# A change to a kernel

A Trainium2 kernel in Tile. Each change is traced through the code before it is run; then its result is given, and at the end why.

## The inputs

From the reference program:

~~~python
kernel_name = 'mk_conv_seq_d4_conv_nchw128_f8d26d'
~~~

The reference program's inputs, by name, type and shape:

~~~text
x: float32 [2, 128, 64, 64]
L0_conv_gn_w: float32 [128]
L0_conv_gn_b: float32 [128]
L0_conv_w_qkv: float32 [384, 128]
L0_conv_b_qkv: float32 [384]
L0_conv_w_proj: float32 [128, 128]
L0_conv_b_proj: float32 [128]
L1_conv_cv1_w: float32 [64, 128, 3, 3]
L1_conv_cv1_g: float32 [64]
L1_conv_cv1_b: float32 [64]
L1_conv_conv0_w: float32 [128, 64, 9, 9]
L1_conv_conv0_g: float32 [128]
L1_conv_conv0_b: float32 [128]
L1_conv_offx_w: float32 [18, 64, 3, 3]
L1_conv_offx_b: float32 [18]
L1_conv_offx_g: float32 [18]
L1_conv_offx_beta: float32 [18]
L1_conv_dscx_w: float32 [128, 64, 9]
L1_conv_dscx_b: float32 [128]
L1_conv_gnx_g: float32 [128]
L1_conv_gnx_b: float32 [128]
L1_conv_offy_w: float32 [18, 64, 3, 3]
L1_conv_offy_b: float32 [18]
L1_conv_offy_g: float32 [18]
L1_conv_offy_beta: float32 [18]
L1_conv_dscy_w: float32 [128, 64, 9]
L1_conv_dscy_b: float32 [128]
L1_conv_gny_g: float32 [128]
L1_conv_gny_b: float32 [128]
L1_conv_fuse_w: float32 [128, 384, 1, 1]
L1_conv_fuse_g: float32 [128]
L1_conv_fuse_b: float32 [128]
L2_conv_w1: float32 [128, 128, 3, 3]
L2_conv_b1: float32 [128]
L2_conv_w2: float32 [128, 128, 3, 3]
L2_conv_b2: float32 [128]
L3_conv_ln_w: float32 [128]
L3_conv_ln_b: float32 [128]
L3_conv_W_in: float32 [512, 128]
L3_conv_conv_w: float32 [256, 1, 4]
L3_conv_conv_b: float32 [256]
L3_conv_W_xp: float32 [40, 256]
L3_conv_W_dt: float32 [256, 8]
L3_conv_b_dt: float32 [256]
L3_conv_A_log: float32 [256, 16]
L3_conv_Dp: float32 [256]
L3_conv_W_out: float32 [128, 256]
L3_conv_W_fuse: float32 [128, 512]
L3_conv_b_fuse: float32 [128]
~~~

## The kernel

This version passes the check below. Parts that the changes do not touch are left out, as marked.

~~~python
from contextlib import ExitStack
import numpy as np
import concourse.bass as bass
import concourse.tile as tile
from concourse import mybir
from concourse.masks import make_identity
from concourse._compat import with_exitstack
F32 = mybir.dt.float32
F16 = mybir.dt.float16
BF16 = mybir.dt.bfloat16
F32R = mybir.dt.float32r
I32 = mybir.dt.int32
# ... lines 13 to 15 left out
PSUM = bass.MemoryType.PSUM
P = 128
NB = 2
HW = 64
L = HW * HW
BLK = 512
NBLK = L // BLK
RB = BLK // HW
NH = 4
CH = P // NH
# ... lines 26 to 42 left out
def interior(g, b, r0=0, rows=HW):
    return g.xa[:, b, 1 + r0 : 1 + r0 + rows, 1 : 1 + HW]
def columns(g, b, w0, n):
    return g.xa[:, b, 1 : 1 + HW, 1 + w0 : 1 + w0 + n].rearrange("p h w -> p w h")
def img(t):
    return t.rearrange("p (r w) -> p r w", w=HW)
# ... lines 49 to 51 left out
def group_affine(g, sm, ps_tile, mv, grp, gamma, beta, eps, unbias):
# ... lines 53 to 62 left out
    nc.scalar.activation(sd, ps_tile[:, 1:2], AF.Sqrt, bias=eps, scale=unbias)
# ... lines 64 to 74 left out
def layer0(g, I):
    nc, tc = g.nc, g.tc
    with ExitStack() as ctx:
# ... lines 78 to 92 left out
        with ExitStack() as pctx:
# ... lines 94 to 104 left out
            top = pw.tile([P, NB, 2, NBLK], F32, name="top")
            cs = pw.tile([P, NBLK, 2, BLK], F32, name="cs")
# ... lines 107 to 124 left out
            def group_norm(b):
                st = sm.tile([P, NBLK, 6], F32, name="st")
                for k in range(NBLK):
# ... lines 128 to 133 left out
                for k in range(NBLK):
                    x = img(q4[b][:, k * BLK : (k + 1) * BLK])
                    nc.scalar.activation(interior(g, b, k * RB, RB), x, AF.Identity, bias=sh, scale=sc)
            def rotated(b, k, j):
                n1 = ("bq", "bk")[j]
                pq = psq.tile([P, 2, BLK], F32, name="pq")
                for i in range(2):
                    nc.tensor.matmul(pq[:, i, :], wqk[:, 2 * j + i, :], interior(g, b, k * RB, RB), start=True, stop=True)
# ... lines 142 to 151 left out
            def values(b, k):
                pv = psg.tile([P, BLK], F32, name="pm")
                for r in range(RB):
                    half = slice(64 * (r % 2), 64 * (r % 2) + 64)
                    nc.tensor.matmul(
                        pv[half, r // 2 * P : (r // 2 + 1) * P], g.xa[:, b, 1 + k * RB + r, 1 : 1 + HW], wv,
# ... lines 158 to 166 left out
            with tc.manual_schedule():
                due = []
                group_norm(0)
                for n in range(NB * NBLK):
                    b, k = divmod(n, NBLK)
# ... lines 172 to 179 left out
                    if n == NBLK + 2:
# ... lines 181 to 215 left out
def attend(g, v3, wpt, bo, qd, kd, q4, k4):
# ... lines 217 to 219 left out
    with ExitStack() as ctx:
# ... lines 221 to 226 left out
        def scores(group):
# ... lines 228 to 236 left out
            nc.scalar.activation(e[:, :n, :], ps[:, :n, :], AF.Exp)
# ... lines 238 to 264 left out
        def project(b, qb):
            pp = pss.tile([P, GR, BLK], F32, name="ps")
            nc.tensor.matmul(pp[:, 0, :], wpt, att[b][:, qb * BLK : (qb + 1) * BLK], start=True, stop=True)
            xv = interior(g, b, qb * RB, RB)
            nc.vector.scalar_tensor_tensor(xv, img(pp[:, 0, :]), bo, xv, ALU.add, ALU.add)
        units = [
            (b, h, qb, kb) for b in range(NB) for h in range(NH) for qb in range(NBLK) for kb in range(NS)
        ]
        held, done = [], []
        for u in range(0, len(units), 4):
            if done and u % NS == 4 * 7:
                project(*done.pop(0))
# ... lines 277 to 286 left out
        for x in done:
            project(*x)
def attend_any(g, v3, wp3, bo, qd, kd, q4):
    nc, tc = g.nc, g.tc
    NS = L // P
    with ExitStack() as ctx:
        big = ctx.enter_context(tc.tile_pool(name="l0big", bufs=1))
        sm = ctx.enter_context(tc.tile_pool(name="l0sm", bufs=2))
        at = ctx.enter_context(tc.tile_pool(name="l0at", bufs=2))
# ... lines 296 to 300 left out
        for b in range(NB):
# ... lines 302 to 331 left out
            for qt in range(NS):
                aT = sm.tile([96, NH, P], F32, name="aT")
                for h in range(NH):
                    s16, nm, e16 = scores(qt, h)
                    nc.scalar.activation(e16, s16, AF.Exp, bias=nm)
# ... lines 337 to 353 left out
                xv = interior(g, b, qt * 2, 2)
                nc.vector.scalar_tensor_tensor(xv, img(pp), bo, xv, ALU.add, ALU.add)
# ... lines 356 to 377 left out
def stem_and_wide(g, I, hz, fw):
# ... lines 379 to 384 left out
    with ExitStack() as ctx:
# ... lines 386 to 398 left out
        for b in range(NB):
            nc.sync.dma_start(g.xs[b].rearrange("c (h w) -> c h w", w=HW), interior(g, b))
# ... lines 401 to 419 left out
        def stem(k):
            r0 = k * RB
            pc = ps.tile([P, BLK], F32, name="m")
            for t in range(9):
                dy, dx = divmod(t, 3)
                for b in range(NB):
                    nc.tensor.matmul(
                        pc[64 * b : 64 * b + 64, :], cw[:, t, :],
                        g.xa[:, b, r0 + dy : r0 + dy + RB, dx : dx + HW],
                        start=(t == 0), stop=(t == 8),
                    )
            nc.scalar.activation(
                hz[:, KC + r0 : KC + r0 + RB, KC : KC + HW], img(pc), AF.Gelu,
                bias=vec(g, "cv1_b"), scale=vec(g, "cv1_g"),
            )
        def combine(k, x, r0, r1):
            base = k * (HW - CR)
            for q in range(NQ):
# ... lines 438 to 444 left out
                elif x == 3:
# ... lines 446 to 465 left out
        def fuse(k, b, c, t):
            pf = ps.tile([P, BLK], F32, name="m")
            nc.tensor.matmul(pf, fw[:, 0, :], t, start=True, stop=True)
            xv = interior(g, b, k * RP, RP)[:, :, c : c + 4 * NF - 3 : 4]
# ... lines 470 to 474 left out
        with tc.manual_schedule():
            for k in range(NBLK):
# ... lines 477 to 479 left out
                if k * RB < CR:
                    combine(0, 1, k * RB, min((k + 1) * RB, CR))
# ... lines 482 to 486 left out
            for k in range(HW // RP):
                for x in (1, 2, 3, 4, 0, 5):
# ... lines 489 to 495 left out
                    for b in range(NB):
# ... lines 497 to 499 left out
                        elif x == 3:
                            nc.scalar.copy(p, m[b])
                        elif x == 2:
                            nc.vector.tensor_sub(d, s, m[b])
                            nc.vector.tensor_add(s, s, m[b])
                        elif x == 4:
# ... lines 506 to 512 left out
                        elif x == 0:
# ... lines 514 to 518 left out
                    for _, _, _, t in ready:
                        nc.scalar.activation(t, t, AF.Silu, bias=vec(g, "conv0_b"), scale=vec(g, "conv0_g"))
# ... lines 521 to 524 left out
def offsets(g, I, hz, pos):
    nc, tc = g.nc, g.tc
    with ExitStack() as ctx:
# ... lines 528 to 534 left out
        grid = a.tile([P, NBLK // 2, BLK], F32, name="grid")
# ... lines 536 to 543 left out
        def conv(k):
            pc = ps.tile([P, BLK], F32, name="pc")
            for t in range(9):
                dy, dx = divmod(t, 3)
                x0 = KC - 1 + dx
                for e in range(2):
                    y0 = (k + e) * RB + KC - 1 + dy
                    nc.tensor.matmul(
                        pc[64 * e : 64 * e + 64, :], ow[:, t, :], hz[:, y0 : y0 + RB, x0 : x0 + HW],
# ... lines 553 to 555 left out
        def place(k, pc):
            th = sm.tile([P, BLK], F32, name="th")
            nc.scalar.activation(th, pc, AF.Tanh, bias=ob, scale=ov[:, 0:1])
# ... lines 559 to 564 left out
            for e in range(2):
                r0 = (k + e) * RB
                for di in range(2):
                    out = img(yt[32 * di : 32 * di + 32])
                    if di == 0:
                        out = out.rearrange("p w h -> p h w")
                    src = img(y0[64 * e + 32 * di : 64 * e + 32 * di + 32])
                    eng = nc.gpsimd if e else nc.vector
                    eng.tensor_scalar(out[:, r0 : r0 + RB, :], src, 0.0, HW - 1.0, ALU.max, ALU.min)
        with tc.manual_schedule():
            last = None
            for k in range(0, NBLK, 2):
# ... lines 577 to 583 left out
def snakes(g, ctx, hz, pos, dsc, dsw, grp, fw):
# ... lines 585 to 594 left out
    psb = ctx.enter_context(tc.tile_pool(name="l1psb", bufs=2, space=PSUM))
# ... lines 596 to 602 left out
    sf = sm.tile([P, NB, NBLK, 6], F32, name="st2", bufs=1)
    def transposed(di, n):
        if di > 1 or n >= HW // CN:
            return
        pt = psb.tile([P, BLK], F32, name="pb")
# ... lines 608 to 627 left out
    def hat(di, m):
        if di < 2:
            v = hats[di, m].rearrange("p x t i h -> p (x t i h)")
            nc.scalar.activation(v, v, AF.Abs, bias=vec(g, "npixel"))
# ... lines 632 to 661 left out
    def convolve(di, j, st):
        acc = [psa.tile([P, RB, HW], F32, name=f"acd{b}") for b in range(NB)]
        for b in range(NB):
            half = slice(64 * b, 64 * b + 64)
            u0 = KC + j * RB
            src = (
                hz[half, KC : KC + HW, u0 : u0 + RB].rearrange("p h w -> p w h") if di == 0
                else hz[half, u0 : u0 + RB, KC : KC + HW]
            )
            nc.tensor.matmul(acc[b], dsc[half, di, :], src, start=True, stop=False)
        for b in range(NB):
            jobs = []
            for t in range(NT):
                i = 0
                while i < RB:
                    slot = (j * RB + i + t) % RING
                    n = min(RB - i, RING - slot)
# ... lines 679 to 686 left out
            nc.scalar.activation(o, flat(acc[b]), AF.Identity, bias=vec(g, f"dsc{'xy'[di]}_b"))
            nc.vector.bn_stats(st[:, b, j, :], o)
    def affine(di, st):
# ... lines 690 to 693 left out
        pg = psb.tile([P, BLK], F32, name="pb")
# ... lines 695 to 702 left out
        nc.scalar.activation(rs, pg[:, NB : 2 * NB], AF.Sqrt, bias=g.eps5)
# ... lines 704 to 708 left out
    def share(di, b, j, c):
        v = {}
        def silu():
            v["o"] = om.tile([P, BLK], F32, name="osil2")
            src = oraw[:, b, j * BLK : (j + 1) * BLK]
            nc.scalar.activation(v["o"], src, AF.Silu, bias=c[1][:, b : b + 1], scale=c[0][:, b : b + 1])
            v["p"] = psb.tile([P, BLK], F32, name="pb")
            nc.tensor.matmul(v["p"], fw[:, 1 + di, :], v["o"], start=True, stop=True)
        def add():
            v["f"] = columns(g, b, j * RB, RB) if di == 0 else interior(g, b, j * RB, RB)
            nc.vector.tensor_add(v["f"], v["f"], img(v["p"]))
            if di == 1:
                nc.scalar.activation(v["f"], v["f"], AF.Silu, bias=vec(g, "fuse_b"), scale=vec(g, "fuse_g"))
        def stats():
            if di == 1:
                nc.vector.bn_stats(sf[:, b, j, :], v["f"].rearrange("p r w -> p r w"))
                if j == NBLK - 1:
# ... lines 726 to 732 left out
    with tc.manual_schedule():
# ... lines 734 to 738 left out
        for n in range(2 * NCH):
            di, m = divmod(n, NCH)
            if m == 0:
                st = sm.tile([P, NB, NBLK, 6], F32, name="st1")
# ... lines 743 to 751 left out
            if n == NCH:
                c = affine(0, st0)
                later = in_turn([share(0, b, j, c) for j in range(NBLK) for b in range(NB)])
# ... lines 755 to 759 left out
        later = in_turn([share(1, b, j, c) for b in range(NB) for j in range(NBLK)])
# ... lines 761 to 771 left out
def gate(g, b, r0, rows, e, xr, dst, view, eng):
    nc = g.nc
    nc.sync.dma_start(xr, g.xs[b][:, r0 * HW : (r0 + rows) * HW])
    fu = interior(g, b, r0, rows)
    nc.scalar.activation(img(e), fu, AF.Square, bias=g.stat[:, b, 0:1])
    nc.scalar.activation(e, e, AF.Sigmoid, bias=g.half, scale=g.stat[:, b, 1:2])
    nc.vector.tensor_mul(img(e), img(e), fu)
    eng.tensor_add(dst, view(xr), view(e))
def quad_weights(g, u, raw, scale):
# ... lines 781 to 785 left out
    nc.vector.tensor_scalar(u[:, :, 1:3, :], u[:, :, 1:3, :], -scale / 6.0, None, ALU.mult)
# ... lines 787 to 789 left out
    nc.vector.tensor_scalar(u[:, :, 3:5, :], u[:, :, 3:5, :], scale / 24.0, None, ALU.mult)
    nc.vector.tensor_scalar(u[:, :, 0, :], g0, 0.25 * scale, None, ALU.mult)
    nc.vector.tensor_scalar(u[:, :, 5, :], g2, scale, None, ALU.mult)
def layer2(g, I):
# ... lines 794 to 799 left out
    with ExitStack() as ctx:
# ... lines 801 to 852 left out
        def gated(b, k):
            r0, r1 = (0, 17, 33, 49, 64)[k : k + 2]
            n = r1 - r0
            dst = first[b][:, :, r0:r1, 0:NQ]
            if g.gates:
                t = wk.tile([P, 2, 17 * HW], F32, name="gt")
                gate(g, b, r0, n, t[:, 0, : n * HW], t[:, 1, : n * HW], dst, by_column, nc.gpsimd if b else nc.vector)
            else:
                nc.vector.tensor_copy(dst, interior(g, b, r0, n).rearrange("p r (i c) -> p c r i", c=4))
            places = [v[0][b][:, x, 1 + r0 : 1 + r1, :] for x in (0, 5)]
            combine(v[0][b], r0, first[b], r0, n, differences(first[b], r0, n, places))
        def settle(b):
            nc.scalar.copy(image[b], first[b])
        def block(step, j, b, k):
            m = {}
            for x in (1, 2, 3, 4, 0, 5):
                m[x] = ps.tile([P, BLK], F32, name="m")
                for dy in range(3):
                    r0 = k * RP + dy
                    nc.tensor.matmul(
                        m[x], weights[j][:, dy, x, :], v[j][b][:, x, r0 : r0 + RP, :].rearrange("p r i -> p (r i)"),
                        start=(dy == 0), stop=(dy == 2),
                    )
            s, p = (wk.tile([P, BLK], F32, name=f"m{i}", bufs=2) for i in range(2))
            d, q = (wk.tile([P, BLK], F32, name=f"t{i}") for i in (3, 4))
            nc.scalar.activation(s, m[1], AF.Identity, bias=vec(g, "b1") if j == 0 else b23)
            nc.scalar.copy(p, m[3])
            nc.vector.tensor_sub(d, s, m[2])
            nc.vector.tensor_add(s, s, m[2])
            nc.vector.tensor_sub(q, p, m[4])
            nc.vector.tensor_add(p, p, m[4])
            t = mid[k % 2]
            y = [t[:, c, :, 0:NQ] for c in range(4)]
            stt = nc.vector.scalar_tensor_tensor
            stt(y[1], rows_of(q), 2.0, rows_of(d), ALU.mult, ALU.add)
            stt(y[2], rows_of(p), 4.0, rows_of(s), ALU.mult, ALU.add)
            stt(d, q, 8.0, d, ALU.mult, ALU.add)
            nc.vector.tensor_add(s, s, p)
            nc.vector.tensor_add(y[0], rows_of(s), rows_of(m[0]))
            nc.vector.tensor_add(y[3], rows_of(d), rows_of(m[5]))
            xv = image[b][:, :, k * RP : (k + 1) * RP, 0:NQ]
            if j == 0:
                nc.scalar.activation(inner(t), inner(t), AF.Relu)
                where = (v[1][b], k * RP, t, 0, RP)
            elif step < 2:
                nc.vector.tensor_add(xv, xv, inner(t))
                where = (v[0][b], k * RP, image[b], k * RP, RP)
            else:
                nc.vector.tensor_add(inner(t), inner(t), xv)
                if k == NK - 1:
                    for n in range(NK):
                        out = interior(g, b, n * RP, RP).rearrange("p r (i c) -> p c r i", c=4)
                        nc.scalar.activation(out, inner(mid[n]), AF.Relu)
                where = None
            if due:
                combine(*due.pop())
            if where:
                due.append((*where, differences(*where[2:])))
        due = []
        with tc.manual_schedule():
            for b in range(NB):
                nc.gpsimd.memset(first[b][:, :, :, NQ:], 0.0)
                for e in (0, HP - 1):
                    nc.gpsimd.memset(v[0][b][:, :, e, :], 0.0)
            nc.gpsimd.memset(mid[0][:, :, :, NQ:], 0.0)
            for k in range(4):
                gated(0, k)
            settle(0)
            quad_weights(g, u2, raw.rearrange("p (y x o) -> p y x o", y=3, x=3), 1.0 / 3.0)
            nc.gpsimd.memset(mid[1][:, :, :, NQ:], 0.0)
            for step in range(3):
                for j in range(2):
                    for b in range(NB):
                        if step == 0 and j == 0:
                            for e in (0, HP - 1):
                                nc.gpsimd.memset(v[1][b][:, :, e, :], 0.0)
                        for k in range(NK):
                            block(step, j, b, k)
                            if step == j == b == 0:
                                gated(1, 2 * k)
                                gated(1, 2 * k + 1)
                        if step == j == b == 0:
                            settle(1)
# ... lines 936 to 942 stand in the diff
    with ExitStack() as ctx:
        a = ctx.enter_context(tc.tile_pool(name="l3a", bufs=1))
        dr = ctx.enter_context(tc.tile_pool(name="l3dr", bufs=2, space=bass.MemoryType.DRAM))
        psd = ctx.enter_context(tc.tile_pool(name="l3psd", bufs=3, space=PSUM))
        psb = ctx.enter_context(tc.tile_pool(name="l3psb", bufs=2, space=PSUM))
        psy = ctx.enter_context(tc.tile_pool(name="l3psy", bufs=1, space=PSUM))
        psm = ctx.enter_context(tc.tile_pool(name="l3psm", bufs=2, space=PSUM))
        winz = a.tile([P, 2, P], F32, name="winz")
        nc.sync.dma_start(winz, I["winzT"])
        wxp = a.tile([P, 2, 72], F32, name="wxp")
        nc.sync.dma_start(wxp, I["wxpT"])
        wdt = a.tile([72, P], F32, name="wdt")
        for hf in range(2):
            nc.sync.dma_start(wdt[32 + 32 * hf : 40 + 32 * hf], I["wdtT"][:, hf])
        am = a.tile([P, 2, 4, NNG], F32, name="am")
        nc.sync.dma_start(am, I["alog4"])
        onesm = a.tile([P, P], F32, name="onesm")
        nc.vector.memset(onesm, 1.0 / P)
        mt = a.tile([P, 2, 4, P], F32, name="mt")
        wcs = a.tile([P, 2, 4, P], F32, name="wcs")
        with ExitStack() as sctx:
            st = sctx.enter_context(tc.tile_pool(name="l3st", bufs=1))
            wout = st.tile([P, 2, P], F32, name="wout")
            nc.sync.dma_start(wout, I["wout"])
            wfu = st.tile([P, 4, P], F32, name="wfu")
            nc.sync.dma_start(wfu, I["wfuseT"])
            for hf in range(2):
                pw = psb.tile([P, BLK], F32, name="pbc")
                nc.tensor.matmul(pw, wout[:, hf, :], wfu.rearrange("p d o -> p (d o)"), start=True, stop=True)
                nc.vector.tensor_copy(mt[:, hf].rearrange("p d o -> p (d o)"), pw)
            winx = st.tile([P, 2, P], F32, name="winx")
            nc.sync.dma_start(winx, I["winX"])
            for hf in range(2):
                pw = psb.tile([P, BLK], F32, name="pbc")
                for s in range(4):
                    ws = st.tile([P, P], F32, name="ws", bufs=2)
                    nc.vector.tensor_scalar(ws, winx[:, hf, :], vec(g, f"cw{hf}_{3 - s}"), None, ALU.mult)
                    nc.tensor.transpose(pw[:, s * P : (s + 1) * P], ws, g.ident)
                nc.vector.tensor_copy(wcs[:, hf].rearrange("p s o -> p (s o)"), pw)
        d4 = ctx.enter_context(tc.tile_pool(name="l3d4", bufs=2))
        wk = ctx.enter_context(tc.tile_pool(name="l3wk", bufs=4))
        up = ctx.enter_context(tc.tile_pool(name="l3u", bufs=2))
        ck = ctx.enter_context(tc.tile_pool(name="l3ck", bufs=2))
        sel = a.tile([4 * N_STATE, 2 * NNG, NJ, 32], F32R, name="sel")
        for p0 in (0, 32):
            nc.vector.tensor_copy(
                sel[p0 : p0 + 32].rearrange("p n j c -> p (n j) c"),
                g.ident[p0 : p0 + 32, p0 : p0 + 32].unsqueeze(2).to_broadcast([32, 32, 32]),
            )
        less = a.tile([2 * N_STATE, 32], F32R, name="less")
        nc.vector.tensor_scalar(less, g.ident[0:32, 0:32], -1.0, None, ALU.mult)
        fold = a.tile([P, 32], F32, name="fold")
        for j in range(NJ):
            nc.vector.tensor_copy(fold[32 * j : 32 * j + 32], g.ident[32 * j : 32 * j + 32, 32 * j : 32 * j + 32])
        ddp = a.tile([P, 2, P], F32, name="ddp")
        for hf in range(2):
            nc.vector.tensor_scalar(ddp[:, hf, :], g.ident, vec(g, f"dp_{hf}"), None, ALU.mult)
        hl = a.tile([P, 2, NNG, 4, 1], F32, name="hl")
# ... lines 1001 to 1025 stand in the diff
        def by_column(k):
            return xt[:, HC : HC + L].rearrange("p (w h) -> p h w", h=HW)[:, k * RB : (k + 1) * RB, :]
        def ln_store(b, k):
            nc.scalar.activation(
                by_column(k) if b else by_row(k), img(N[k, "xc"]), AF.Identity, bias=vec(g, "ln_b"), scale=vec(g, "ln_w")
            )
        def turn(b, k):
            if b:
                nc.scalar.copy(by_row(k), by_column(k))
            else:
                nc.scalar.copy(by_column(k), by_row(k))
        dirs = (
            ((0, False, False), (2, True, False), (3, True, True), (1, False, True)),
            ((2, True, False), (3, True, True), (0, False, False), (1, False, True)),
        )
        blocks = [
            (b, nd, c)
            for b in range(NB)
            for nd in range(4)
            for c in (range(NBLK - 1, -1, -1) if dirs[b][nd][2] else range(NBLK))
        ]
        NBK = len(blocks)
        def reverse(i):
            b, nd, _ = blocks[i]
            return dirs[b][nd][2]
        S = {}
        def window(blk, shift):
            b, nd, c = blk
            f0 = c * BLK - shift
            if dirs[b][nd][1]:
                return xt[:, HC + f0 : HC + f0 + BLK]
            return flat(xn)[:, HB * HW + f0 : HB * HW + f0 + BLK]
        def conv(i, hf):
            blk = blocks[i]
            sgn = -1 if dirs[blk[0]][blk[1]][2] else 1
            pu = S[i]["pu", hf] = psm.tile([P, BLK], F32, name="pm3")
            for s in range(4):
                nc.tensor.matmul(pu, wcs[:, hf, s, :], window(blk, sgn * s), start=(s == 0), stop=(s == 3))
        def conv_silu(i):
            u = S[i]["u"] = up.tile([P, 2, BLK], F32, name="u")
            for hf in range(2):
                nc.scalar.activation(u[:, hf, :], S[i].pop(("pu", hf)), AF.Silu, bias=vec(g, f"cb_{hf}"))
            nc.scalar.preload_act_table_set("natural_log_exp_and_others")
        def zproj(i):
            S[i]["pz"] = []
            for hf in range(2):
                pz = psm.tile([P, BLK], F32, name="pm3")
                nc.tensor.matmul(pz, winz[:, hf, :], window(blocks[i], 0), start=True, stop=True)
                S[i]["pz"].append(pz)
        def zproj_silu(i):
            z = S[i]["z"] = up.tile([P, 2, BLK], F32, name="z")
            for hf, pz in enumerate(S[i].pop("pz")):
                nc.scalar.activation(z[:, hf, :], pz, AF.Silu)
            nc.scalar.preload_act_table_set("natural_log_exp_and_others")
        def xproj(i):
            S[i]["px"] = px = psm.tile([P, BLK], F32, name="pm3")
            for hf in range(2):
                nc.tensor.matmul(px[:72, :], wxp[:, hf, :], S[i]["u"][:, hf, :], start=(hf == 0), stop=(hf == 1))
        def xproj_copy(i):
            px = S[i].pop("px")
            S[i]["xd"] = ck.tile([72, BLK], F32, name="xd", bufs=1)
            nc.scalar.copy(S[i]["xd"], px[:72, :])
            bc = S[i]["bc"] = ck.tile([4 * N_STATE, BLK], F32R, name="bc")
            nc.scalar.copy(bc[0:32], px[0:32, :])
        def bc_store(i):
            S[i]["bx"] = dr.tile([2 * N_STATE, BLK], F32, name="bx")
            nc.sync.dma_start(S[i]["bx"], S[i]["xd"][: 2 * N_STATE])
        def xproj_rest(i):
            pl = S[i]["pl"] = psm.tile([P, BLK], F32, name="pm3")
            for hf in range(2):
                nc.tensor.matmul(pl[:32, :], wxp[:, hf, 0:32], S[i]["u"][:, hf, :], start=(hf == 0), stop=False)
            nc.tensor.matmul(pl[:32, :], less, S[i]["bc"][0:32], start=False, stop=True)
        def rest_copy(i):
            nc.scalar.copy(S[i]["bc"][32:64], S[i].pop("pl")[0:32, :])
        def delta(i, hf):
            pdt = S[i]["pdt", hf] = psm.tile([P, BLK], F32, name="pm3")
            r = slice(32 + 32 * hf, 40 + 32 * hf)
            nc.tensor.matmul(pdt, wdt[r], S[i]["xd"][r], start=True, stop=True)
        def softplus(i, hf):
            pdt = S[i].pop(("pdt", hf))
            dd = S[i]["dd", hf] = ck.tile([P, 2, BLK], F32, name="dd")
            nc.scalar.activation(dd[:, 1, :], pdt, AF.Abs, bias=vec(g, f"bdt_{hf}"))
            nc.scalar.activation(dd[:, 0, :], pdt, AF.Relu, bias=vec(g, f"bdt_{hf}"))
            nc.scalar.activation(dd[:, 1, :], dd[:, 1, :], AF.Exp, scale=-1.0)
            nc.scalar.activation(dd[:, 1, :], dd[:, 1, :], AF.Ln, bias=g.one)
        def sum_parts(i, hf):
            ps = S[i]["dt", hf] = psm.tile([P, BLK], F32, name="pm3")
# ... lines 1113 to 1127 left out
            for x in range(2):
                src = dx[:, x, :].rearrange("(q c) t -> c q t", c=32)
                for j in range(NJ):
                    nc.sync.dma_start(dd4[32 * j : 32 * j + 32, x], src)
            s_["d4", hf] = dd4
        def weights(k):
            i, hf, ng = groups[k]
            pb = psb.tile([P, BLK], F32, name="pbc")
            nc.tensor.matmul(pb, sel[:, ng].rearrange("p j c -> p (j c)"), S[i]["bc"], start=True, stop=True)
            G[k] = {"pb": pb}
        def copies(i, x, ng):
            if x == "b" and ND[0][ng] == ND[1][ng] == 4:
                return
            t = S[i][x, ng] = ck.tile([P, BLK], F32, name=f"{x}4_{ng}", bufs=1)
            r0 = NJ * ng + (N_STATE if x == "c" else 0)
            for j in range(NJ):
                nc.sync.dma_start(t[32 * j : 32 * j + 32], S[i]["bx"][r0 + j].partition_broadcast(32))
        def db_dve(k):
            i, hf, ng = groups[k]
            x, n = G[k], ND[hf][ng]
            x["db"] = wk.tile([P, 4, BLK], F32, name="db")
            nc.vector.tensor_tensor(
                x["db"][:, :n, :], x.pop("pb").unsqueeze(1).to_broadcast([P, n, BLK]), S[i]["d4", hf][:, 1, :n, :], ALU.mult
            )
        def db_pool(k):
            i, hf, ng = groups[k]
            x, n = G[k], ND[hf][ng]
            if n == 4:
                return
            nc.gpsimd.tensor_tensor(
                x["db"][:, n:, :], S[i]["b", ng].unsqueeze(1).to_broadcast([P, 4 - n, BLK]), S[i]["d4", hf][:, 1, n:, :], ALU.mult
            )
        def expo(k, q):
            i, hf, ng = groups[k]
            da = psd.tile([P, BLK], F32, name="da")
            nc.scalar.activation(da, S[i]["d4", hf][:, 0, q, :], AF.Exp, scale=am[:, hf, q, ng : ng + 1])
            G[k]["da", q] = da
        def scan(k, q):
            i, hf, ng = groups[k]
            d0, d1 = G[k].pop(("da", q)), G[k]["db"][:, q, :]
            if reverse(i):
                d0, d1 = d0[:, ::-1], d1[:, ::-1]
            first = i % NBLK == 0
            nc.vector.tensor_tensor_scan(d1, d0, d1, 0.0 if first else hl[:, hf, ng, q, :], ALU.mult, ALU.add)
        def keep(k):
            i, hf, ng = groups[k]
            last = 0 if reverse(i) else BLK - 1
            nc.scalar.copy(hl[:, hf, ng], G[k]["db"][:, :, last : last + 1])
        def cmul(k):
            i, hf, ng = groups[k]
            v = G[k]["db"]
            nc.gpsimd.tensor_mul(v, v, S[i]["c", ng].unsqueeze(1).to_broadcast([P, 4, BLK]))
        def sums(k):
            i, hf, ng = groups[k]
            if ng == 0:
                py = S[i]["y", hf] = psy.tile([P, BLK], F32, name="py")
                nc.tensor.matmul(py, ddp[:, hf, :], S[i]["u"][:, hf, :], start=True, stop=False)
            for q in range(4):
                nc.tensor.matmul(
                    S[i]["y", hf][32 * q : 32 * q + 32, :], fold, G[k]["db"][:, q, :],
                    start=False, stop=(ng == NNG - 1),
                )
            del G[k]
        def gate(i, hf):
            s_ = S[i]
            gt = s_["gt", hf] = ck.tile([P, BLK], F32, name="gt")
            nc.vector.tensor_tensor(gt, s_.pop(("y", hf)), s_["z"][:, hf, :], ALU.mult)
        def project(i):
            b, nd, c = blocks[i]
            s_ = S[i]
            pf = s_["pf"] = psm.tile([P, BLK], F32, name="pm3")
            s_["xv"] = columns(g, b, c * RB, RB) if dirs[b][nd][1] else interior(g, b, c * RB, RB)
            nc.tensor.matmul(img(pf), g.ident, s_["xv"], start=True, stop=False)
            for hf in range(2):
                nc.tensor.matmul(pf, mt[:, hf, dirs[b][nd][0], :], s_["gt", hf], start=False, stop=(hf == 1))
        def finish(i):
            b, nd, c = blocks[i]
            s_ = S.pop(i)
            if nd == 0:
                nc.scalar.activation(s_["xv"], img(s_["pf"]), AF.Identity, bias=vec(g, "b_fuse"))
# ... lines 1208 to 1214 stand in the diff
        G = {}
        def begin(i):
            if i < NBK:
                S[i] = {}
                conv(i, 0)
        def front_act(i, slot):
            if i < NBK:
                if slot == 0:
                    xproj_copy(i)
                elif slot == 1:
                    softplus(i, 0)
                elif slot == 2:
                    softplus(i, 1)
                    sum_copy(i, 0)
                elif slot == 3:
                    sum_copy(i, 1)
                    rest_copy(i)
                elif slot == 4:
                    zproj_silu(i)
            if i + 1 < NBK and slot == 7:
                conv_silu(i + 1)
        def transfers(i, slot):
            if i < NBK:
                if slot == 1:
                    bc_store(i)
                elif slot == 4:
                    spread_store(i, 0)
                elif slot == 5:
                    spread_load(i, 0)
                    spread_store(i, 1)
            if slot == 0 and i - 1 < NBK:
                spread_load(i - 1, 1)
            for x, ahead in (("b", 3), ("c", 1)):
                j, ng = divmod(8 * (i - 1) + slot + ahead, 8)
                if ng < NNG and 0 < j < NBK:
                    copies(j, x, ng)
        def front_pe(i, slot):
            if i < NBK:
                if slot == 0:
                    xproj(i)
                elif slot == 1:
                    delta(i, 0)
                    delta(i, 1)
                elif slot == 2:
                    sum_parts(i, 0)
                elif slot == 3:
                    sum_parts(i, 1)
                    xproj_rest(i)
                elif slot == 4:
                    zproj(i)
            if i + 1 < NBK:
                if slot == 5:
                    begin(i + 1)
                elif slot == 6:
                    conv(i + 1, 1)
        def front_pool(i, slot):
# ... lines 1271 to 1282 stand in the diff
            nc.vector.tensor_scalar(am, am, -1.0, None, ALU.mult)
            nc.vector.memset(xt[:, :HC], 0.0)
            nc.vector.memset(xt[:, HC + L :], 0.0)
            nc.vector.memset(xn[:, HB - 1, HW - HC :], 0.0)
            nc.vector.memset(xn[:, HB + HW, :HC], 0.0)
            for t in range(NBLK + 2):
                slot = t - 2
                if slot == 6:
                    for k in range(2):
                        weights(k)
                    db_dve(0)
                    db_pool(0)
                if slot >= 0:
                    front_pe(0, slot)
                    front_act(0, slot)
                    front_pool(0, slot)
                if slot == 1:
                    bc_store(0)
                elif slot in (3, 4):
                    spread_store(0, slot - 3)
                    if slot == 3:
# ... lines 1304 to 1312 stand in the diff
                    conv_silu(0)
            for ng in range(1, NNG):
                copies(0, "b", ng)
                copies(0, "c", ng)
            units = [(k, q) for k in range(len(groups)) for q in range(4)]
# ... lines 1318 to 1324 stand in the diff
                ended = 1 <= k <= len(groups)
# ... lines 1326 to 1334 stand in the diff
                        scan(k, q)
# ... lines 1336 to 1359 stand in the diff
    nc = tc.nc
    g = Ctx()
    g.nc, g.tc = nc, tc
    keep = ctx.enter_context(tc.tile_pool(name="keep", bufs=1))
    g.xa = keep.tile([P, NB, HP, HP], F32, name="xa")
    for b in range(NB):
        if 0 not in layers:
            nc.sync.dma_start(interior(g, b), I["x"][b].rearrange("c (h w) -> c h w", w=HW))
    for e in (0, HP - 1):
        nc.gpsimd.memset(g.xa[:, :, e, :], 0.0)
        nc.gpsimd.memset(g.xa[:, :, 1 : HP - 1, e], 0.0)
    g.vecs = keep.tile([P, len(VEC)], F32, name="vecs")
    nc.scalar.dma_start(g.vecs, I["vecs"])
    g.ident = keep.tile([P, P], F32, name="ident")
    make_identity(nc, g.ident)
    cst = keep.tile([P, 4], F32, name="cst")
    for i, v in enumerate((1e-6, 1e-5, 1.0, 0.5)):
        nc.vector.memset(cst[:, i : i + 1], v)
    g.eps6, g.eps5, g.one, g.half = (cst[:, i : i + 1] for i in range(4))
    if 0 in layers:
        layer0(g, I)
    with tc.tile_pool(name="l2w", bufs=1) as pool:
        with tc.tile_pool(name="l2stage", bufs=1) as stage:
            raw = stage.tile([P, 9, P], F32, name="raw")
            nc.scalar.dma_start(raw, I["w1T"])
            g.u1 = pool.tile([P, 3, 6, P], F32, name="u1")
            quad_weights(g, g.u1, raw.rearrange("p (y x) o -> p y x o", x=3), 1.0)
        dr = ctx.enter_context(tc.tile_pool(name="dr", bufs=1, space=bass.MemoryType.DRAM))
        g.xs = [dr.tile([P, L], F32, name=f"xs{b}") for b in range(NB)]
        g.stat = pool.tile([P, NB, 2], F32, name="stat")
        g.gates = 1 in layers
        if 1 in layers:
            layer1(g, I)
        if 2 in layers:
            layer2(g, I)
        elif 1 in layers:
            with tc.tile_pool(name="l1g", bufs=1) as gp:
                t = gp.tile([P, 2, L], F32, name="t")
                for b in range(NB):
                    gate(g, b, 0, HW, t[:, 0], t[:, 1], interior(g, b), img, nc.vector)
    if 3 in layers:
        layer3(g, I, out)
    else:
        for b in range(NB):
            nc.sync.dma_start(out[b].rearrange("c (h w) -> c h w", w=HW), interior(g, b))
def _constants():
    dh = P // 2
    inv_freq = 1.0 / 10000.0 ** (np.arange(0, dh, 2, dtype=np.float32) / dh)
    f = np.arange(HW, dtype=np.float32)[:, None] * inv_freq[None, :]
    fh = np.broadcast_to(f[:, None, :], (HW, HW, P // 4))
    fw = np.broadcast_to(f[None, :, :], (HW, HW, P // 4))
    freqs = np.concatenate([fh, fw], axis=-1).reshape(L, dh)
    scale = 1.0 / np.sqrt(np.sqrt(CH))
    sign = np.tile(np.array([-1.0, 1.0], np.float32), P // 2)[:, None]
    cossin = scale * np.stack(
        [np.repeat(np.cos(freqs), 2, axis=1).T, sign * np.repeat(np.sin(freqs), 2, axis=1).T], axis=1
    )
    hsel = np.kron(np.eye(NH, dtype=np.float32), np.ones((CH, 1), np.float32))
    grp_mod = np.kron(np.full((P // 4, P // 4), 4.0 / P, np.float32), np.eye(4, dtype=np.float32))
    grp_div = np.kron(np.eye(P // 4, dtype=np.float32), np.full((4, 4), 0.25, np.float32))
    one = np.zeros((K9, K9), np.float32)
    for t in range(K9):
        for s in range(min(t, KC), max(t, KC) + 1):
            if s != KC:
                one[s, t] = 1.0
    cum = np.zeros((64, 64), np.float32)
    for o in (0, 9, 32, 41):
        cum[o : o + 9, o : o + 9] = one
    grid = np.zeros((64, HW, HW), np.float32)
    grid[0:18] = np.arange(HW, dtype=np.float32)[:, None]
    grid[32:50] = np.arange(HW, dtype=np.float32)[None, :]
    return {
        "cossin": cossin.astype(np.float32), "hsel": hsel, "grp_mod": grp_mod, "grp_div": grp_div, "cum": cum,
        "grid": grid.reshape(64, L),
    }
def _arrays(i):
    i = {k: np.asarray(v) for k, v in i.items()}
    l0 = {k[8:]: v for k, v in i.items() if k.startswith("L0_conv_")}
    l1 = {k[8:]: v for k, v in i.items() if k.startswith("L1_conv_")}
    l2 = {k[8:]: v for k, v in i.items() if k.startswith("L2_conv_")}
# ... lines 1440 to 1499 left out
~~~

## The check

Each version is built for the chip and then run in the instruction-level simulator with its race detector on. The run must end, and the outputs must be finite and agree with the reference within bounds. A version can fail by a data race, a semaphore race, a deadlock, NaN or inf, wrong values, a read of memory that it has not written, or a refusal by the build. The simulator fills memory that was never written with NaN and refuses most reads of bytes that still belong to an earlier tile. Tile gives a tile its slot at its first write; tiles of one tag take their slots in the order in which the code first writes them, while other ready work may be reordered; a deadlock over slots is found when the kernel is built. The race detector takes semaphore waits and drains, with what follows from them, as order. Queue order serves between TensorE's matmuls and transposes, except in the row-tile case below; on another engine it does not order a compute instruction's write after an earlier compute instruction's read, whatever the distance. It also counts as data races, when nothing orders them, two engines on one PSUM bank and 32-partition quadrant, reads included; two matmuls from different row tiles of one tiling mode into one bank and quadrant; and two Pool instructions in which different Q7 cores both read or both write the same 16 partitions, the cores being counted from each operand's start partition. A wait on an engine's compute instruction covers its earlier compute instructions. Most reads of SBUF or PSUM bytes last written under another tensor's name are refused, padding included.

## Change 1, to the kernel above

~~~diff
--- before.py
+++ after.py
@@ -936,7 +936,7 @@
 def layer3(g, I, out):
     nc, tc = g.nc, g.tc
     NJ = 4
-    ND = ((2, 4, 1, 4), (1, 4, 1, 4))
+    ND = ((4, 2, 1, 4), (1, 4, 1, 4))
     NNG = N_STATE // NJ
     HB = 1
     HC = 3
@@ -1001,25 +1001,29 @@
         xn = a.tile([P, HW + 2 * HB, HW], F32, name="xn")
         xt = a.tile([P, L + 2 * HC], F32, name="xt")
         N = {}
+        def ln_tile():
+            return psd.tile([P, BLK], F32, name="da")
         def ln_mean(b, k):
-            N[k, "mean"] = psb.tile([P, BLK], F32, name="pbc")
+            N[k, "mean"] = ln_tile()
             nc.tensor.matmul(N[k, "mean"], onesm, interior(g, b, k * RB, RB), start=True, stop=True)
-        def ln_square(b, k):
+        def ln_less(b, k):
             if b == 0:
                 t = wk.tile([P, 4, BLK], F32, name="db")
                 N[k, "xc"], N[k, "sq"] = t[:, 0, :], t[:, 1, :]
             else:
                 N[k, "xc"] = ck.tile([P, BLK], F32, name="xc", bufs=1)
                 N[k, "sq"] = ck.tile([P, BLK], F32, name="sq", bufs=1)
-            xc = N[k, "xc"]
-            nc.vector.tensor_sub(img(xc), interior(g, b, k * RB, RB), img(N[k, "mean"]))
-            nc.scalar.activation(N[k, "sq"], xc, AF.Square)
+            nc.vector.tensor_sub(img(N[k, "xc"]), interior(g, b, k * RB, RB), img(N[k, "mean"]))
+        def ln_square(b, k):
+            nc.scalar.activation(N[k, "sq"], N[k, "xc"], AF.Square)
         def ln_var(b, k):
-            N[k, "var"] = psb.tile([P, BLK], F32, name="pbc")
+            N[k, "var"] = ln_tile()
             nc.tensor.matmul(N[k, "var"], onesm, N[k, "sq"], start=True, stop=True)
+        def ln_log(b, k):
+            nc.scalar.activation(N[k, "sq"], N[k, "var"], AF.Ln, bias=g.eps5)
+        def ln_root(b, k):
+            nc.scalar.activation(N[k, "sq"], N[k, "sq"], AF.Exp, scale=-0.5)
         def ln_scale(b, k):
-            nc.scalar.activation(N[k, "sq"], N[k, "var"], AF.Ln, bias=g.eps5)
-            nc.scalar.activation(N[k, "sq"], N[k, "sq"], AF.Exp, scale=-0.5)
             nc.gpsimd.tensor_mul(N[k, "xc"], N[k, "xc"], N[k, "sq"])
         def by_row(k):
             return xn[:, HB + k * RB : HB + (k + 1) * RB, :]
@@ -1208,7 +1212,7 @@
             elif nd < 3:
                 nc.scalar.copy(s_["xv"], img(s_["pf"]))
             else:
-                res = ck.tile([P, BLK], F32, name="sq", bufs=1)
+                res = ck.tile([P, BLK], F32, name="res", bufs=1)
                 nc.scalar.copy(res, s_["pf"])
                 nc.sync.dma_start(out[b, :, c * BLK : (c + 1) * BLK], res)
         groups = [(i, hf, ng) for i in range(NBK) for hf in range(2) for ng in range(NNG)]
@@ -1271,12 +1275,10 @@
             if i < NBK:
                 if slot in (3, 4):
                     spread(i, slot - 3)
-        LN = {0: ln_mean, 1: ln_square, 3: ln_var, 4: ln_scale, 5: ln_store}
-        def next_norm(i, slot):
+        def next_norm(i):
             b, k = divmod(i, 4 * NBLK)
             k -= 4 * NBLK - 2 - NBLK
-            if b + 1 < NB and 0 <= k < NBLK and slot in LN:
-                LN[slot](b + 1, k)
+            return (b + 1, k) if b + 1 < NB and 0 <= k < NBLK else None
         with tc.manual_schedule():
             tc.keep_in_program_order(nc.scalar.preload_act_table_set("natural_log_exp_and_others"))
             nc.scalar.activation(am, am, AF.Exp)
@@ -1304,9 +1306,12 @@
                         spread_load(0, 0)
                         copies(0, "b", 0)
                         copies(0, "c", 0)
-                for s in LN:
-                    if 0 <= t - s // 3 < NBLK:
-                        LN[s](0, t - s // 3)
+                if t < NBLK:
+                    for part in (ln_mean, ln_less, ln_square):
+                        part(0, t)
+                if 0 <= t - 1 < NBLK:
+                    for part in (ln_var, ln_log, ln_root, ln_scale, ln_store):
+                        part(0, t - 1)
                 if t == 1:
                     begin(0)
                     conv(0, 1)
@@ -1318,7 +1323,7 @@
             AHEAD = 2
             for u in range(AHEAD):
                 expo(*units[u])
-            for k in range(len(groups) + 6):
+            for k in range(len(groups) + 7):
                 i, slot = divmod(k, 8)
                 live = k < len(groups)
                 more = k + 1 < len(groups)
@@ -1326,9 +1331,19 @@
                 transfers(i + 1, slot)
                 if k + 2 < len(groups):
                     weights(k + 2)
+                norm = next_norm(i)
+                if slot == 6 and 1 <= i <= NBK:
+                    finish(i - 1)
                 for q in range(4):
+                    if norm and slot == 3 and q == 3:
+                        ln_log(*norm)
                     if 4 * k + q + AHEAD < len(units):
                         expo(*units[4 * k + q + AHEAD])
+                    if norm and q == 0:
+                        if slot == 0:
+                            ln_mean(*norm)
+                        elif slot == 3:
+                            ln_var(*norm)
                     if q == 0 and ended:
                         keep(k - 1)
                     if live:
@@ -1336,24 +1351,34 @@
                     for j, hf in (((k - 6) // 8, 0), ((k - 10) // 8, 1)):
                         if q == 1 and 8 * j + 6 + 4 * hf == k and 0 <= j < NBK:
                             gate(j, hf)
+                if norm and slot == 0:
+                    ln_less(*norm)
                 if more:
                     db_dve(k + 1)
                     db_pool(k + 1)
                 if ended:
                     cmul(k - 1)
-                if i >= 1 and i <= NBK:
-                    if slot == 5:
-                        project(i - 1)
-                        finish(i - 1)
+                if slot == 5 and 0 <= k - 2 < len(groups):
+                    sums(k - 2)
+                if slot == 5 and 1 <= i <= NBK:
+                    project(i - 1)
                 front_pe(i + 1, slot)
                 front_act(i + 1, slot)
                 front_pool(i + 1, slot)
+                if norm:
+                    if slot == 1:
+                        ln_square(*norm)
+                    elif slot == 3:
+                        ln_root(*norm)
+                    elif slot == 4:
+                        ln_scale(*norm)
+                    elif slot == 6:
+                        ln_store(*norm)
                 if live:
-                    next_norm(i, slot)
                     if slot == 6 and i % (4 * NBLK) < NBLK // 2:
                         for n in range(2):
                             turn(blocks[i][0], 2 * (i % (4 * NBLK)) + n)
-                if 0 <= k - 2 < len(groups):
+                if slot != 5 and 0 <= k - 2 < len(groups):
                     sums(k - 2)
 @with_exitstack
 def body(ctx, tc, I, out, layers=(0, 1, 2, 3), dump=None):
~~~

### Trace

**Step 1. Hunks in order.**
- `ND` row 0 goes from (2,4,1,4) to (4,2,1,4). It touches `db_dve`, `db_pool`, and `copies` for tag `b4_1`.
- The LN helpers are split. `mean` and `var` move from psb tag `pbc` (2 banks) to psd tag `da` (3 banks).
- `res` leaves tag `sq` for its own tag in `ck`, 2 KiB.
- The `LN` table is gone, and `next_norm` now returns (b, k) or None.
- The prologue calls the LN parts explicitly for t and t-1.
- The main loop has one more trip. `finish` moves to slot 6, LN parts are placed around the scans, and `sums` at slot 5 moves before `project`.

**Step 2. `ND` and who writes `b4_1`.** `copies` returns early only for `x == "b" and ND[0][ng] == ND[1][ng] == 4`. The pairs are now ng0 (4,1), ng1 (2,4), ng2 (1,1) and ng3 (4,4), so ng1 is copied. For block 0, `for ng in range(1, NNG): copies(0, "b", ng)` covers it before the main loop. For later blocks, `transfers(i + 1, slot)` gives divmod(8i+slot+3, 8), so slot 6 yields block i+1, ng 1. `bc_store(i+1)` ran at slot 1.

The only reader of `b4_1` is hf 0, because hf 1 has n=4 and returns. That is group 8i+1, issued in loop 8i. The copy at slot 6 of the block comes well after that reader, so bufs=1 blocks nothing. With n=2, the vector engine writes `db[:, :2]` and Pool writes `db[:, 2:]`, both [P,2,512]. Group (0,0) has n=4 and needs no `b`. Every quarter of `db` is written.

**Step 3. Space.** The growth is two 2 KiB tags, `b4_1` and `res`.
- keep: xa 34,848 if HP is 66, plus roughly 800 for the small tiles.
- l3a: 1024+576+512+128+512+4096+4096+4096+128+128+1024+128+16896+16408 = 49,752.
- d4 32,768; wk 32,768; up 16,384.
- ck before: xd 2048, bc 4096, dd 8192, two b 4096, four c 8192, gt 4096, xc and sq 4096, giving 34,816. Now 38,912.

The total is about 206,200 against 212,992, the roughly 208 KiB that the Trainium skill's SBUF page gives as usable. `HP`, the `VEC` length and lines 1113 to 1127 are not shown, but `dx` there is reshaped across partitions and looks like DRAM. About 6.5 KiB remains. PSUM stays at 3+2+1+2 = 8 banks, provided `name="da"` shares its tag. The `pm3` tiles already share two banks under many variable names, so it does.

**Step 4. Prologue.** At t=0, mean, less and square run for k=0. At t=1 they run for k=1, then var, log, root, scale and store for k=0. At t=8 only k=7 finishes. No `expo` precedes this loop's end, so `da` holds LN tiles only: mean(t) is freed by `ln_less`, var(t-1) by `ln_log`. The old table ran s=0,1 at t and s=3,4,5 at t-1, the same order. `ln_log` overwrites `sq` only after `var` exists, which follows the matmul's read of `sq`. Nothing is left open here.

**Step 5. Can `ln_mean` deadlock over `da`?** Take i=22, slot 0, k=176. At q=0, `expo(706)` leaves da(704), da(705) and da(706) holding all three banks. `ln_mean` is next in code and needs a bank that only `scan(176, 0)` frees, which is written later. That scan needs da(704), `db` of group 176 made in the loop before, and `hl` from `keep` eight groups earlier. None depends on a later PE instruction, so TensorE stalls and the scan proceeds.

At q=1, `expo(707)` takes da(705)'s bank after its scan. At q=2, `expo(708)` takes da(706)'s. At q=3, `expo(709)` takes da(707)'s bank, or on strict rotation mean's bank after `ln_less`. `ln_less` sits on Vector behind scan q=3, whose da(707) is already written. Scalar waits, but none of the scans or `ln_less` needs a Scalar instruction behind `expo(709)`. `ln_less` also needs the previous `xc` stored, done at slot 6 of the earlier trip. No cycle forms.

**Step 6. Same question for `ln_var` at slot 3.** It takes its bank after scan q=0. `sq` comes from `ln_square` at slot 1. `ln_log` stands on Scalar before q=3's `expo`, and its matmul waits only on that first scan. It then frees the bank. `ln_root` follows after `front_act`, `ln_scale` at slot 4 and `ln_store` at slot 6. The chain's part at slot 3 closes at `elif slot == 3: ln_root(*norm)`.

The PSUM page of the Trainium skill warns that two engines on one bank and quadrant collide. Here each change of owner is a slot release: scan's read before the matmul's write, then `ln_less` or `ln_log` before the next `expo`. Tile orders those by semaphore. Both matmuls use `start=True`, so old has_written bits do not matter.

**Step 7. Is `xt` overwritten too soon or filled too late?** `next_norm` gives k = i%32 - 22, so i=22 to 29 for batch 1; i≥32 gives None. At i=22, slot 6, `ln_store(1, 0)` writes every column of `xt`. Batch 0 uses `xt` for blocks 8 to 23. Block 23's last read is `zproj(23)` at slot 4 of i=22; block 24 uses `xn`. The last store is at i=29, slot 6, and `begin(32)` comes at i=30, slot 5. Both edges hold.

**Step 8. `finish` one slot later.** At slot 5, `project(i-1)` takes one `pm3` bank and `begin(i+2)` the other; both `pz` banks were read at slot 4. At slot 6, `finish` precedes `conv(i+2, 1)`, so `pf` is free for it. `S.pop(i-1)` is after gate hf 1 at slot 2; later `sums`, `transfers` and front calls use S[i] or above.

The last finish is i=NBK, slot 6, k=len+6, inside `range(len(groups) + 7)`. Between project and finish nothing else writes that `xv`, and `pf` carries the read-before-write order. `res` is written by Scalar, then read by the DMA.

**Step 9. `sums` at slot 5.** k=8i+5 sums group 8i+3, whose `cmul` ran in loop 8i+4. `gate(i, 0)` at slot 6 reads the completed `py`. `if slot != 5` prevents a second call, so `del G[k]` runs once.

**Step 10. Weighing.** The riskiest access is `ln_mean`'s first write into a full `da` ring ahead of the freeing scan. It is closed by `scan(k, q)`, whose operands were all issued earlier. A smaller risk is the unseen lines in the space sum. No fault was met, and the forecast is a pass.

Verdict before the run: it passes the check (chance of passing: 84 in 100).

### Result

The version passed the check. It also gave the right result on a Trainium2 chip.

## Why change 1 passed

A near version deadlocked:

~~~text
DeadlockException: Deadlock detected!
Tile pm3_40854 (needed by I-40855, InstMatmult from kernel.py::1021) is waiting for a slot of tag 'pm3' (without tag= or offset=, a tile's tag is its name) of pool 'l3psm' (bufs=2); all of that tag's slots are held by pm3_40827, pm3_40849.
If the tiles on a line above must be live at the same time, raise bufs= for their tag or give some of them another tag.
  line 1521, in kernel: with tile.TileContext(nc) as tc:
~~~

From that version to this one:

~~~diff
--- before.py
+++ after.py
@@ -1002,8 +1002,8 @@
         xt = a.tile([P, L + 2 * HC], F32, name="xt")
         N = {}
-        def ln_tile(b):
-            return psd.tile([P, BLK], F32, name="da") if b else psm.tile([P, BLK], F32, name="pm3")
+        def ln_tile():
+            return psd.tile([P, BLK], F32, name="da")
         def ln_mean(b, k):
-            N[k, "mean"] = ln_tile(b)
+            N[k, "mean"] = ln_tile()
             nc.tensor.matmul(N[k, "mean"], onesm, interior(g, b, k * RB, RB), start=True, stop=True)
         def ln_less(b, k):
@@ -1018,5 +1018,5 @@
             nc.scalar.activation(N[k, "sq"], N[k, "xc"], AF.Square)
         def ln_var(b, k):
-            N[k, "var"] = ln_tile(b)
+            N[k, "var"] = ln_tile()
             nc.tensor.matmul(N[k, "var"], onesm, N[k, "sq"], start=True, stop=True)
         def ln_log(b, k):
~~~

The riskiest place is the prologue, where batch 0's norm shares PSUM with the first blocks' projections. `return psd.tile([P, BLK], F32, name="da")` keeps it right: no `expo` is issued before that loop ends, so the three `da` banks serve only `mean`, which `ln_less` frees, and `var`, which `ln_log` frees.

The near version gave batch 0 a `pm3` tile, of which there are two. At t=7, `front_pe(0, 5)` calls `begin(1)`, whose `conv(1, 0)` takes one; at t=8, slot 6, `conv(1, 1)` takes the other. Only `conv_silu(1)` frees them, at slot 7, t=9. Between stands `ln_var(0, 7)`. On Scalar, `ln_log(0, 7)`, which needs that matmul's result, is written before `conv_silu(1)`, so under `tc.manual_schedule()` the release waits behind the request.

The message names InstMatmult at the `ln_var` line, needing pm3_40854. The pair it names is `conv(1, 0)` and `conv(1, 1)` by the count: the tiles and instructions written from pm3_40827 on, with `weights(0)`, `weights(1)` and `db_dve(0)` among them, lead exactly to pm3_40849, and its four matmuls lead to pm3_40854 and I-40855. The deciding rule comes from the message and the code order: when all of a tag's slots are held, one of them must come free before the next first write.

In the main loop `ln_mean` may find `da` full, but `scan(k, q)`, on Vector, frees a bank without waiting for that matmul.

The trace in hindsight. The forecast was right. Step 4 decided it, with "No `expo` precedes this loop's end, so `da` holds LN tiles only"; this is what the near version's `pm3` tiles lacked. Steps 5 and 6 closed the main loop, and their unit numbers 704 to 709 recount correctly. Step 10 ranked the main-loop `ln_mean` as riskiest, while the near run broke in the prologue; its reason still holds. The space sum in step 3 rested on left-out lines and an assumed `HP`; the pass settles that it fits in the build, and the chip run that the result is right there.

To carry over. When a change moves scratch tiles to another PSUM tag in a manually ordered loop, list what holds that tag's slots at each trip, the last trips included, and check that each release can happen without the waiting instruction.
